# A change to a kernel

A Trainium2 kernel in Tile for eight cores. Each change is traced through the code before it is run; then its result is given, and at the end why.

## The inputs

From the reference program:

~~~python
kernel_name = 'mk_decoder_postln_d1_seqx_r4_9a6dfa'
~~~

The reference program's inputs, by name, type and shape, before any split over the cores:

~~~text
x: bfloat16 [16, 256, 512]
ctx_2048: bfloat16 [16, 256, 512]
L0_attn_Wq: bfloat16 [512, 512]
L0_attn_bq: bfloat16 [512]
L0_attn_Bq: bfloat16 [16, 512]
L0_attn_Aq: bfloat16 [512, 16]
L0_attn_Wk: bfloat16 [512, 512]
L0_attn_bk: bfloat16 [512]
L0_attn_Bk: bfloat16 [16, 512]
L0_attn_Ak: bfloat16 [512, 16]
L0_attn_Wv: bfloat16 [512, 512]
L0_attn_bv: bfloat16 [512]
L0_attn_Bv: bfloat16 [16, 512]
L0_attn_Av: bfloat16 [512, 16]
L0_attn_Wo: bfloat16 [512, 512]
L0_attn_bo: bfloat16 [512]
L0_attn_Bo: bfloat16 [16, 512]
L0_attn_Ao: bfloat16 [512, 16]
L0_xattn_decay: bfloat16 [1, 16, 1]
L0_ffn_w1: bfloat16 [2048, 512]
L0_ffn_b1: bfloat16 [2048]
L0_ffn_ln_g: bfloat16 [2048]
L0_ffn_ln_b: bfloat16 [2048]
L0_ffn_w2: bfloat16 [512, 2048]
L0_ffn_b2: bfloat16 [512]
~~~

## The kernel

This version passes the check below.

~~~python
from concourse import mybir
from concourse.masks import make_identity
CORES = ("core_a", "core_b", "hbm")
def input_shard_spec():
    return {
        "x": (CORES, None, None),
        "ctx_2048": (CORES, None, None),
        "L0_ffn_w1": (CORES, None),
        "L0_ffn_w2": (None, CORES),
    }
def kernel(tc, ins, outs):
    nc = tc.nc
    dt = mybir.dt
    BF, F32, F16 = dt.bfloat16, dt.float32, dt.float16
    A = mybir.AluOpType
    AF = mybir.ActivationFunctionType
    X = mybir.AxisListType.X
    V, S, G, T = nc.vector, nc.scalar, nc.gpsimd, nc.tensor
    EPS = 1e-5
    FMAX = 3.4028235e38
    ALL = [list(range(8))]
    out = outs[0]
    x, ctx = ins["x"], ins["ctx_2048"]
    W = {w: ins[f"L0_attn_W{w}"] for w in "qkvo"}
    bias = {w: ins[f"L0_attn_b{w}"] for w in "qkvo"}
    LB = {w: ins[f"L0_attn_B{w}"] for w in "qkvo"}
    LA = {w: ins[f"L0_attn_A{w}"] for w in "qkvo"}
    import contextlib
    def run(*gens):
        live = [[g, n, 0] for g, n in gens]
        while live:
            live.sort(key=lambda e: e[2])
            e = live[0]
            try:
                next(e[0])
                e[2] += 1.0 / e[1]
            except StopIteration:
                live.remove(e)
    class Pinned:
        def __init__(self, eng):
            self.eng, self.last, self.on = eng, None, True
        def __getattr__(self, name):
            f = getattr(self.eng, name)
            def call(*a, **k):
                if self.last is None or not self.on:
                    r = f(*a, **k)
                else:
                    with tc.issue_after(self.last):
                        r = f(*a, **k)
                self.last = r.ins
                return r
            return call
    T = Pinned(T)
    S = Pinned(S)
    V = Pinned(V)
    G = Pinned(G)
    S.on = V.on = G.on = False
    with contextlib.ExitStack() as es:
        sb = es.enter_context(tc.sbuf_pool(name="sb", bufs=1))
        wk = es.enter_context(tc.sbuf_pool(name="wk", bufs=2))
        st = es.enter_context(tc.sbuf_pool(name="st", bufs=4))
        ps = es.enter_context(tc.psum_pool(name="ps", bufs=1))
        es.enter_context(nc.allow_low_precision(reason="bf16 tiles"))
        NB4 = 11
        def b4(shape, dtype, name):
            return sb.tile(list(shape), dtype, tag="b4", bufs=NB4, name=name)
        def S1(shape=(128, 512), dtype=F32):
            return ps.tile(list(shape), dtype, tag="S", bufs=6, name="S")
        def pt(shape=(128, 4, 128), dtype=BF):
            return ps.tile(list(shape), dtype, tag="m", bufs=2, name="m")
        def acc(shape=(128, 512), dtype=F32):
            return ps.tile(list(shape), dtype, tag="S", bufs=6, name="S")
        def load(eng, shape, src, name, **kw):
            t_ = sb.tile(shape, BF, name=name, **kw)
            eng.dma_start(out=t_[:], in_=src)
            return t_
        xn, cn, Wn = [None, None], [None, None], {}
        Q1, Q2 = nc.sync, nc.gpsimd
        tok = lambda v: v.rearrange("(t p) d -> p t d", p=128)
        idb = sb.tile([128, 128], BF, name="idb")
        make_identity(nc, idb[:])
        Bm = b4((128, 4, 512), BF, "Bm")
        V.memset(Bm[:], 0.0)
        At = sb.tile([128, 4, 4, 32], BF, name="At")
        G.memset(At[:], 0.0)
        bq1 = sb.tile([128, 512], BF, name="bq1")
        G.memset(bq1[:], 0.0)
        b1r = sb.tile([128, 2048], BF, name="b1r")
        bv1 = sb.tile([128, 512], BF, name="bv1")
        V.memset(bv1[:], 0.0)
        bo1 = sb.tile([128, 512], BF, name="bo1")
        V.memset(bo1[:], 0.0)
        Ar = sb.tile([128, 4, 4, 16], BF, name="Ar")
        xn[0] = load(Q1, [128, 2, 512], tok(x[0]), "xn0")
        Wn["q"] = load(S, [128, 4, 512], tok(W["q"][:]), "Wnq", tag="b4", bufs=NB4)
        for i, w in enumerate("qkvo"):
            (S if i % 2 else Q1).dma_start(out=Ar[:, i], in_=LA[w][:].rearrange("(p t) r -> p t r", t=4))
        for i, w in enumerate("qkvo"):
            (S if i % 2 else Q1).dma_start(out=Bm[32 * i:32 * i + 16, i, :], in_=LB[w][:, :])
        Wn["k"] = load(Q1, [128, 4, 512], tok(W["k"][:]), "Wnk", tag="b4", bufs=NB4)
        Q1.dma_start(out=bq1[0:1, :], in_=bias["q"][:].partition_broadcast(1))
        w1n = load(Q1, [128, 2, 512], tok(ins["L0_ffn_w1"][:]), "w1n")
        w2n = load(Q1, [128, 4, 256], tok(ins["L0_ffn_w2"][:]), "w2n")
        xn[1] = load(Q1, [128, 2, 512], tok(x[1]), "xn1")
        Wn["v"] = load(Q1, [128, 4, 512], tok(W["v"][:]), "Wnv", tag="b4", bufs=NB4)
        rows = sb.tile([4, 128], BF, name="rows")
        Q1.dma_start(out=bv1[0:1, :], in_=bias["v"][:].partition_broadcast(1))
        dec = sb.tile([4, 4], BF, name="dec")
        Q1.dma_start(out=dec[:], in_=ins["L0_xattn_decay"][0].rearrange("(c g) u -> c (g u)", g=4))
        for b in range(2):
            cn[b] = load(Q1, [128, 2, 512], tok(ctx[b]), f"cn{b}")
        Wn["o"] = load(Q1, [128, 4, 512], tok(W["o"][:]), "Wno", tag="b4", bufs=NB4)
        Q1.dma_start(out=bo1[0:1, :], in_=bias["o"][:].partition_broadcast(1))
        b2b = load(Q1, [128, 512], ins["L0_ffn_b2"][:].partition_broadcast(128), "b2b")
        gb = load(Q1, [128, 2048], ins["L0_ffn_ln_g"][:].partition_broadcast(128), "gb")
        G.memset(b1r[:], 0.0)
        Q1.dma_start(out=b1r[0:1, :], in_=ins["L0_ffn_b1"][:].partition_broadcast(1))
        bb = load(Q1, [128, 2048], ins["L0_ffn_ln_b"][:].partition_broadcast(128), "bb")
        wz = sb.tile([128, 512], BF, name="wz")
        V.memset(wz[:], 0.0)
        def warm(n):
            p = S1()
            for _ in range(n):
                T.matmul(p[:], lhsT=wz[:, 0:128], rhs=wz[:], start=True, stop=True)
        idh = sb.tile([128, 128], F16, name="idh")
        V.tensor_copy(out=idh[:], in_=idb[:])
        ones = sb.tile([128, 128], F32, name="ones")
        V.memset(ones[:], 1.0)
        onesb = sb.tile([128, 256], BF, name="onesb")
        V.memset(onesb[:], 1.0)
        ias = []
        for t in range(4):
            ia = sb.tile([128, 128], BF, name=f"ia{t}")
            G.memset(ia[:], 0.0)
            ias.append(ia)
        ex = sb.tile([128, 2], F32, name="ex")
        V.memset(ex[:, 0:1], -0.5)
        V.memset(ex[:, 1:2], 0.5)
        c1536 = sb.tile([128, 1], F32, name="c1536")
        V.memset(c1536[:], 1536.0)
        cm1536 = sb.tile([128, 1], F32, name="cm1536")
        V.memset(cm1536[:], -1536.0)
        sel4 = sb.tile([128, 4], BF, name="sel4")
        V.tensor_reduce(out=sel4[:], in_=idb[:].rearrange("p (g c) -> p c g", c=32)[:, 0:4, :], axis=X, op=A.add)
        sel = sb.tile([128, 4, 128], BF, name="sel")
        V.tensor_copy(out=sel[:], in_=sel4[:].unsqueeze(2).to_broadcast([128, 4, 128]))
        mts, vas = [], []
        for b in range(2):
            mt = sb.tile([128, 2, 4, 32], BF, name=f"mt{b}")
            G.memset(mt[:], 0.0)
            mts.append(mt)
            va = sb.tile([128, 2, 16, 33], BF, name=f"va{b}")
            G.memset(va[:, :, :, 32:33], 1.0)
            vas.append(va)
        xT, WT, rp = [None, None], {}, [None] * 4
        qk = {}
        WG = {}
        def xpose(b):
            t_ = sb.tile([128, 4, 256], BF, name=f"xT{b}")
            xT[b] = t_
            for q in range(2):
                pb = pt()
                for c in range(4):
                    T.transpose(pb[:, c], xn[b][:, q, c * 128:(c + 1) * 128], idb[:])
                V.tensor_copy(out=t_[:, :, q * 128:(q + 1) * 128], in_=pb[:])
                yield
        ATt = sb.tile([128, 512], BF, name="ATt")
        def lora_a():
            for i in range(4):
                G.tensor_copy(out=At[:, :, i, 0:16], in_=Ar[:, i])
            pb = pt()
            for t_ in range(4):
                T.transpose(pb[:, t_], At[:, t_].rearrange("p w r -> p (w r)"), idb[:])
            V.tensor_scalar(out=ATt[:].rearrange("q (p t) -> q t p", t=4), in0=pb[:], scalar1=0.5, scalar2=None, op0=A.mult)
            yield
        LAST = {}
        def wprep(w):
            i = "qkvo".index(w)
            WT[w] = b4((128, 4, 512), F16, f"WT{w}")
            for d in range(4):
                pw_ = S1()
                for o in range(4):
                    T.matmul(pw_[:, o * 128:(o + 1) * 128], lhsT=Wn[w][:, o, d * 128:(d + 1) * 128], rhs=idb[:], start=(o == 0), stop=False, skip_group_check=True)
                LAST["pe"] = T.matmul(pw_[:], lhsT=Bm[:, i, d * 128:(d + 1) * 128], rhs=ATt[:], start=False, stop=True, skip_group_check=True).ins
                if d % 2 == 0 or w in "vo":
                    S.copy(out=WT[w][:, d], in_=pw_[:])
                else:
                    V.tensor_copy(out=WT[w][:, d], in_=pw_[:])
                yield
        def proj(b):
            for w in "qk":
                qk[w, b] = sb.tile([128, 4, 256], F16, name=f"{w}T{b}")
            for h2 in range(2):
                for w in "qk":
                    t_ = qk[w, b]
                    p = S1((128, 2, 256))
                    for oi in range(2):
                        o = 2 * h2 + oi
                        for d in range(4):
                            T.matmul(p[:, oi], lhsT=WT[w][:, d, o * 128:(o + 1) * 128], rhs=xT[b][:, d], start=(d == 0), stop=(d == 3 and w == "k"))
                        if w == "q":
                            T.matmul(p[:, oi], lhsT=bq1[:, o * 128:(o + 1) * 128], rhs=onesb[:], start=False, stop=True)
                    S.copy(out=t_[:, 2 * h2:2 * h2 + 2], in_=p[:])
                    yield
        def projv(b):
            for q in range(2):
                p = S1()
                for d in range(4):
                    T.matmul(p[:], lhsT=xT[b][:, d, q * 128:(q + 1) * 128], rhs=WT["v"][:, d], start=(d == 0), stop=False)
                T.matmul(p[:], lhsT=onesb[:, 0:128], rhs=bv1[:], start=False, stop=True)
                S.copy(out=vas[b][:, q, :, 0:32], in_=p[:].rearrange("p (h e) -> p h e", e=32))
                yield
        def absum():
            asum = sb.tile([128, 2], F32, name="asum")
            jk = wk.tile([128, 1024], BF, tag="u", bufs=4, name="jk")
            for i, wn in enumerate((w1n, w2n)):
                S.activation(out=jk[:], in_=wn[:].rearrange("p a b -> p (a b)"), func=AF.Abs, accum_out=asum[:, i:i + 1])
            p_ = pt((1, 2), F32)
            T.matmul(p_[:], lhsT=ones[:, 0:1], rhs=asum[:], start=True, stop=True)
            mysum = sb.tile([1, 2], F32, name="mysum")
            V.tensor_copy(out=mysum[:], in_=p_[:])
            allsum = sb.tile([1, 8, 2], F32, name="allsum")
            with tc.collective(replica_groups=ALL, shared_outs=[allsum[:]], sems=1) as cc:
                (s0,) = cc.sems
                cc.remote_dma_broadcast_einops(allsum[:], mysum[:], remote_sem=s0, repeat="R p f -> S p R f")
                cc.wait_inc(s0, 16, acquire=[allsum[:]])
            WG["sum"] = allsum
            yield
        def ternary():
            p_ = pt((128, 16), F32)
            T.matmul(p_[:], lhsT=ones[0:1, :], rhs=WG["sum"][:].rearrange("p r f -> p (r f)"), start=True, stop=True)
            mw = sb.tile([128, 2], F32, name="mw")
            V.tensor_reduce(out=mw[:], in_=p_[:].rearrange("p (r f) -> p f r", f=2), axis=X, op=A.add)
            V.tensor_scalar(out=mw[:], in0=mw[:], scalar1=1.0 / (2048 * 512), scalar2=1e-5, op0=A.mult, op1=A.max)
            thr = sb.tile([128, 2], F32, name="thr")
            V.tensor_scalar(out=thr[:], in0=mw[:], scalar1=0.5, scalar2=None, op0=A.mult)
            nthr = sb.tile([128, 2], F32, name="nthr")
            V.tensor_scalar(out=nthr[:], in0=mw[:], scalar1=-0.5, scalar2=None, op0=A.mult)
            mw127 = sb.tile([128, 2], F32, name="mw127")
            V.tensor_scalar(out=mw127[:], in0=mw[:], scalar1=1.0 / 127.0, scalar2=None, op0=A.mult)
            imw = sb.tile([128, 2], F32, name="imw")
            V.reciprocal(out=imw[:], in_=mw127[:])
            WG["mw127"], WG["imw"] = mw127, imw
            snd = b4((128, 2048), BF, "snd")
            ters = []
            for i, wn in enumerate((w1n, w2n)):
                wf = wn[:].rearrange("p a b -> p (a b)")
                neg = wk.tile([128, 1024], BF, tag="u", bufs=4, name="neg")
                G.tensor_scalar(out=neg[:], in0=wf, scalar1=nthr[:, i:i + 1], scalar2=None, op0=A.is_lt)
                ter = wk.tile([128, 1024], BF, tag="x2f", name="ter")
                G.tensor_scalar(out=ter[:], in0=wf, scalar1=thr[:, i:i + 1], scalar2=None, op0=A.is_gt)
                G.tensor_tensor(out=ter[:], in0=ter[:], in1=neg[:], op=A.subtract)
                ters.append(ter)
                yield
            for i, ter in enumerate(ters):
                pb = pt((128, 1024))
                for a in range(4 if i == 0 else 2):
                    for c in range(2 if i == 0 else 4):
                        src = ter[:, c * 512 + a * 128:c * 512 + a * 128 + 128] if i == 0 else ter[:, c * 256 + a * 128:c * 256 + a * 128 + 128]
                        o_ = (a * 256 + c * 128) if i == 0 else (a * 512 + c * 128)
                        T.transpose(pb[:, o_:o_ + 128], src, idb[:])
                S.copy(out=snd[:, i * 1024:(i + 1) * 1024], in_=pb[:])
                yield
            wg = sb.tile([128, 8, 2048], BF, name="wg")
            with tc.collective(replica_groups=ALL, shared_outs=[wg[:]], sems=1) as cc:
                (s0,) = cc.sems
                cc.remote_dma_broadcast_einops(wg[:], snd[:], remote_sem=s0, repeat="R p f -> S p R f")
                cc.wait_inc(s0, 16, acquire=[wg[:]])
            WG["wg"] = wg
            yield
        cols = sb.tile([128, 4], F32, name="cols")
        def decay_cols():
            with tc.issue_after(LAST["dve"]):
                V.tensor_copy(out=rows[:].rearrange("c (g r) -> c g r", r=32), in_=dec[:].unsqueeze(2).to_broadcast([4, 4, 32]))
            pb = pt((128, 4))
            T.transpose(pb[:], rows[:], idb[0:4, 0:4])
            V.tensor_copy(out=cols[:], in_=pb[:])
            yield
        sqs, rTs = {}, {}
        def recurA(b):
            sqT = sqs[b] = b4((128, 4, 256), F32, "sqT")
            for q in range(2):
                pb = pt()
                for c in range(4):
                    T.transpose(pb[:, c], cn[b][:, q, c * 128:(c + 1) * 128], idb[:])
                S.activation(out=sqT[:, :, q * 128:(q + 1) * 128], in_=pb[:], func=AF.Square, scale=2.0 ** -10)
                yield
        def recurB(b):
            rT = rTs[b] = b4((128, 4, 256), BF, "rT")
            for c in range(4):
                V.tensor_tensor_scan(out=rT[:, c], data0=cols[:, c:c + 1].to_broadcast([128, 256]), data1=sqs[b][:, c], initial=0.0, op0=A.mult, op1=A.add)
                if c % 2:
                    yield
            G.tensor_scalar(out=rT[:], in0=rT[:], scalar1=2.0 ** -20, scalar2=2.0 ** 50, op0=A.add, op1=A.min)
        def recurC(b):
            for q in range(2):
                pb = pt()
                for c in range(4):
                    T.transpose(pb[:, c], rTs[b][:, c, q * 128:(q + 1) * 128], idb[:])
                r_ = sb.tile([128, 512], BF, name=f"rp{b}{q}")
                S.copy(out=r_[:], in_=pb[:].rearrange("p a b -> p (a b)"))
                rp[2 * b + q] = r_
                yield
        mTs, ats = [None, None], {}
        def pass1(b, n):
            qT, kT, mt = qk["q", b], qk["k", b], mts[b]
            for c in range(4):
                for g0 in range(0, 4, n):
                    p1 = [S1((128, 2, 256)) for _ in range(n)]
                    for q in range(2):
                        for gi in range(n):
                            g = g0 + gi
                            LAST["pe"] = T.matmul(p1[gi][:, q], lhsT=qT[32 * g:32 * g + 32, c, q * 128:(q + 1) * 128], rhs=kT[32 * g:32 * g + 32, c], start=True, stop=True).ins
                    for gi in range(n):
                        LAST["dve"] = V.tensor_reduce(out=mt[:, :, g0 + gi, c], in_=p1[gi][:], axis=X, op=A.max).ins
                    yield
            mT = sb.tile([128, 256], BF, name=f"mT{b}")
            pb = pt((128, 256))
            for q in range(2):
                T.transpose(pb[:, q * 128:(q + 1) * 128], mt[:, q].rearrange("p g c -> p (g c)"), idb[:])
            V.tensor_scalar(out=mT[:], in0=pb[:], scalar1=-1.0, scalar2=None, op0=A.mult)
            mTs[b] = mT
            yield
        def pass2(b, split=False):
            qT, kT, mT = qk["q", b], qk["k", b], mTs[b]
            at = sb.tile([128, 2, 512], BF, name=f"at{b}")
            ats[b] = at
            def scores(c):
                p2 = [S1((128, 2, 256)) for _ in range(4)]
                for k in range(2):
                    for g in range(4):
                        T.matmul(p2[g][:, k], lhsT=kT[32 * g:32 * g + 32, c, k * 128:(k + 1) * 128], rhs=qT[32 * g:32 * g + 32, c], start=True, stop=False)
                    for g in range(4):
                        T.matmul(p2[g][:, k], lhsT=sel[32 * g:32 * g + 32, c], rhs=mT[32 * g:32 * g + 32, :], start=False, stop=True)
                PTs = []
                for g in range(4):
                    PT = wk.tile([128, 2, 256], BF, name="PT", bufs=8)
                    S.activation(out=PT[:], in_=p2[g][:], func=AF.Exp, scale=32.0 ** -0.5)
                    PTs.append(PT)
                return c, PTs
            def pv(c, PTs):
                po = pt((128, 2, 4, 33), F32)
                for g in range(4):
                    for q in range(2):
                        for k in range(2):
                            T.matmul(po[:, q, g], lhsT=PTs[g][:, k, q * 128:(q + 1) * 128], rhs=vas[b][:, k, 4 * c + g], start=(k == 0), stop=(k == 1))
                if split:
                    yield
                rz = st.tile([128, 2, 4], F32, name="rz")
                V.reciprocal(out=rz[:], in_=po[:, :, :, 32])
                LAST["tt", b, c] = V.tensor_tensor(out=at[:, :, c * 128:(c + 1) * 128].rearrange("p q (h e) -> p q h e", e=32), in0=po[:, :, :, 0:32], in1=rz[:].unsqueeze(3).to_broadcast([128, 2, 4, 32]), op=A.mult).ins
            late = None
            for c in range(4):
                now = scores(c)
                yield
                if late:
                    yield from pv(*late)
                    yield
                late = now
            yield from pv(*late)
            yield
        def pw(o_, i_, e_=0, n=1):
            G.tensor_tensor(out=o_, in0=i_, in1=ex[:, e_:e_ + n], op=A.pow)
        ents, hss = {}, {}
        def tiny(name, n=1):
            return st.tile([128, n], F32, name=name)
        def entry(b, q):
            t = 2 * b + q
            at = ats[b]
            pb = pt()
            for c in range(4):
                T.transpose(pb[:, c], at[:, q, c * 128:(c + 1) * 128], idb[:])
            yield
            oT = wk.tile([128, 4, 128], BF, name="oT")
            V.tensor_copy(out=oT[:], in_=pb[:])
            yield
            p1 = acc()
            for c in range(4):
                T.matmul(p1[:], lhsT=oT[:, c], rhs=WT["o"][:, c], start=(c == 0), stop=False)
            T.matmul(p1[:], lhsT=idb[:], rhs=xn[b][:, q], start=False, stop=False)
            T.matmul(p1[:], lhsT=onesb[:, 0:128], rhs=bo1[:], start=False, stop=True)
            u = wk.tile([128, 512], F32, tag="u", bufs=4, name="u")
            if t == 1:
                S.copy(out=u[:], in_=p1[:])
                p1 = u
            yield
            s6 = st.tile([128, 6], F32, name="s6a")
            V.bn_stats(out=s6[:], in_=p1[:])
            mv1 = tiny("mv1", 2)
            V.bn_aggr(out=mv1[:], in_=s6[:])
            V.scalar_tensor_tensor(out=u[:], in0=p1[:], scalar=mv1[:, 0:1], in1=rp[t][:], op0=A.subtract, op1=A.mult)
            yield
            e1 = tiny("e1")
            V.tensor_scalar(out=e1[:], in0=mv1[:, 1:2], scalar1=EPS, scalar2=2.0 ** -40, op0=A.add, op1=A.mult)
            s6b = st.tile([128, 6], F32, name="s6b")
            V.bn_stats(out=s6b[:], in_=u[:])
            mv2 = tiny("mv2", 2)
            V.bn_aggr(out=mv2[:], in_=s6b[:])
            yield
            e2 = tiny("e2", 2)
            V.tensor_scalar(out=e2[:, 0:1], in0=e1[:], scalar1=EPS, scalar2=mv2[:, 1:2], op0=A.mult, op1=A.add)
            ok = tiny("ok")
            V.tensor_scalar(out=ok[:], in0=e1[:], scalar1=FMAX / 512, scalar2=mv2[:, 1:2], op0=A.mult, op1=A.is_gt)
            V.tensor_scalar(out=e2[:, 1:2], in0=e2[:, 0:1], scalar1=EPS, scalar2=mv2[:, 1:2], op0=A.mult, op1=A.add)
            kk = tiny("kk", 2)
            G.tensor_tensor(out=kk[:], in0=e2[:], in1=ex[:, 0:1].to_broadcast([128, 2]), op=A.pow)
            v = u
            V.tensor_scalar(out=v[:], in0=u[:], scalar1=mv2[:, 0:1], scalar2=None, op0=A.subtract)
            yield
            m2 = tiny("m2")
            V.tensor_reduce(out=m2[:], in_=v[:], axis=X, op=A.max, apply_absolute_value=True)
            V.tensor_scalar(out=kk[:], in0=kk[:], scalar1=ok[:], scalar2=None, op0=A.mult)
            k2, kr = kk[:, 0:1], kk[:, 1:2]
            tt = tiny("tt")
            V.tensor_scalar(out=tt[:], in0=m2[:], scalar1=kr, scalar2=1e-5, op0=A.mult, op1=A.max)
            rt = tiny("rt")
            V.reciprocal(out=rt[:], in_=tt[:])
            sc = tiny("sc")
            V.tensor_scalar(out=sc[:], in0=rt[:], scalar1=kr, scalar2=127.0, op0=A.mult, op1=A.mult)
            qh = wk.tile([128, 512], F16, name="qh")
            S.activation(out=qh[:], in_=v[:], func=AF.Identity, bias=c1536[:], scale=sc[:])
            V.tensor_scalar(out=ias[t][:, 0:1], in0=rt[:], scalar1=WG["imw"][:, 0:1], scalar2=None, op0=A.mult)
            al = tiny("al")
            V.tensor_scalar(out=al[:], in0=tt[:], scalar1=WG["mw127"][:, 0:1], scalar2=None, op0=A.mult)
            ents[t] = (v, k2, al, qh)
            yield
        def entryT(t, act=False):
            v, k2, al, qh = ents[t]
            pq = pt((128, 5, 128), F16)
            ph = pq[:, 4].bitcast(BF)
            T.transpose(ph, ias[t][:], idb[:])
            for c in range(4):
                T.transpose(pq[:, c], qh[:, c * 128:(c + 1) * 128], idh[:])
            iaT = st.tile([128, 128], BF, name="iaT", bufs=2)
            (S.copy if act else V.tensor_copy)(out=iaT[:], in_=ph)
            qT = wk.tile([128, 4, 128], BF, name="q1T")
            if act:
                S.activation(out=qT[:], in_=pq[:, 0:4], func=AF.Identity, bias=cm1536[:], scale=1.0)
            else:
                V.tensor_scalar(out=qT[:], in0=pq[:, 0:4], scalar1=-1536.0, scalar2=None, op0=A.add)
            ents[t] = (None, al, iaT, qT)
            x2s[t] = (v, k2)
            yield
        x2s = {}
        def resid(t):
            v, k2 = x2s[t]
            x2 = rp[t]
            V.scalar_tensor_tensor(out=x2[:], in0=v[:], scalar=k2, in1=b2b[:], op0=A.mult, op1=A.add)
            ents[t] = (x2, *ents[t][1:])
        def mm1(t):
            x2, al, iaT, qT = ents[t]
            wg = WG["wg"]
            hs = sb.tile([128, 2048], BF, tag="b4", bufs=NB4, name=f"hs{t}")
            hss[t] = hs
            for c in range(4):
                p = S1()
                for d in range(4):
                    T.matmul(p[:], lhsT=qT[:, d], rhs=wg[:, 2 * c:2 * c + 2, d * 256:(d + 1) * 256], start=(d == 0), stop=False)
                T.matmul(p[:], lhsT=iaT[:], rhs=b1r[:, c * 512:(c + 1) * 512], start=False, stop=True)
                S.activation(out=hs[:, c * 512:(c + 1) * 512], in_=p[:], func=AF.Silu, scale=al[:])
                yield
        hh = {}
        M = {}
        def stG(t):
            m = M[t] = {}
            h = m["h"] = b4((128, 2048), BF, "h")
            sh = m["sh"] = tiny("sh")
            S.activation(out=h[:], in_=hss[t][:], func=AF.Gelu, accum_out=sh[:])
        def stQd(t):
            m = M[t]
            h = m["h"]
            mv = tiny("mvh", 2)
            s6 = st.tile([128, 4, 6], F32, name="s6h")
            for c in range(4):
                V.bn_stats(out=s6[:, c], in_=h[:, c * 512:(c + 1) * 512])
            V.bn_aggr(out=mv[:], in_=s6[:])
            va = tiny("va")
            V.tensor_scalar(out=va[:], in0=mv[:, 1:2], scalar1=EPS, scalar2=None, op0=A.add)
            rs = tiny("rs")
            pw(rs[:], va[:])
            m.update(mu=mv[:, 0:1], rs=rs)
        def stQa(t):
            m = M[t]
            sh2 = m["sh2"] = tiny("sh2")
            S.activation(out=hss[t][:], in_=m["h"][:], func=AF.Square, accum_out=sh2[:])
        def stQb(t):
            m = M[t]
            mut = tiny("mu")
            mu = mut[:]
            V.tensor_scalar(out=mu, in0=m["sh"][:], scalar1=1.0 / 2048, scalar2=None, op0=A.mult)
            mu2 = tiny("mu2")
            V.tensor_tensor(out=mu2[:], in0=mu, in1=mu, op=A.mult)
            va = tiny("va")
            V.scalar_tensor_tensor(out=va[:], in0=m["sh2"][:], scalar=1.0 / 2048, in1=mu2[:], op0=A.mult, op1=A.subtract)
            V.tensor_scalar(out=va[:], in0=va[:], scalar1=0.0, scalar2=EPS, op0=A.max, op1=A.add)
            rs = tiny("rs")
            pw(rs[:], va[:])
            m.update(mu=mu, rs=rs)
        def stY(t):
            m = M[t]
            y = m["y"] = m["h"]
            V.tensor_scalar(out=y[:], in0=m["h"][:], scalar1=m["mu"], scalar2=m["rs"][:], op0=A.subtract, op1=A.mult)
            yield
            V.tensor_tensor(out=y[:], in0=y[:], in1=gb[:], op=A.mult)
            yield
            V.tensor_tensor(out=y[:], in0=y[:], in1=bb[:], op=A.add)
            yield
        def stYa(t):
            m = M[t]
            nb = tiny("nb")
            V.tensor_scalar(out=nb[:], in0=m["mu"], scalar1=m["rs"][:], scalar2=-1.0, op0=A.mult, op1=A.mult)
            y = m["y"] = m["h"]
            S.activation(out=y[:], in_=m["h"][:], func=AF.Identity, bias=nb[:], scale=m["rs"][:])
        def stYb(t):
            y = M[t]["y"]
            V.tensor_tensor(out=y[:], in0=y[:], in1=gb[:], op=A.mult)
            yield
            V.tensor_tensor(out=y[:], in0=y[:], in1=bb[:], op=A.add)
            yield
        def stZ(t):
            m = M[t]
            m["y2"] = hss[t]
            sm = m["sm"] = tiny("sm", 2)
            S.activation(out=hss[t][:], in_=m["y"][:], func=AF.Square, accum_out=sm[:, 0:1])
        def stX(t):
            m = M[t]
            sm = m["sm"]
            V.tensor_scalar(out=m["y2"][:], in0=m["y2"][:], scalar1=1.0, scalar2=0.0, op0=A.mult, op1=A.max, accum_out=sm[:, 1:2])
            V.tensor_scalar(out=sm[:, 0:1], in0=sm[:, 0:1], scalar1=1.0 / 2048, scalar2=EPS, op0=A.mult, op1=A.add)
            rm = m["rm"] = tiny("rm", 2)
            pw(rm[:], sm[:], 0, 2)
        def stXd(t):
            m = M[t]
            rm = m["rm"] = tiny("rm", 2)
            V.tensor_reduce(out=rm[:, 1:2], in_=m["y"][:], axis=X, op=A.max, apply_absolute_value=True)
            sm = m["sm"]
            V.tensor_scalar(out=sm[:, 0:1], in0=sm[:, 0:1], scalar1=1.0 / 2048, scalar2=EPS, op0=A.mult, op1=A.add)
            pw(rm[:, 0:1], sm[:, 0:1])
        def stK(t):
            m = M[t]
            rm = m["rm"]
            t3 = tiny("t3")
            V.tensor_scalar(out=t3[:], in0=rm[:, 1:2], scalar1=rm[:, 0:1], scalar2=1e-5, op0=A.mult, op1=A.max)
            rt3 = tiny("rt3")
            V.reciprocal(out=rt3[:], in_=t3[:])
            f3 = tiny("f3")
            V.tensor_scalar(out=f3[:], in0=rt3[:], scalar1=rm[:, 0:1], scalar2=127.0, op0=A.mult, op1=A.mult)
            m["q3"] = b4((128, 2048), F16, "q3")
            V.tensor_scalar(out=m["q3"][:], in0=m["y"][:], scalar1=f3[:], scalar2=1536.0, op0=A.mult, op1=A.add)
            rbe = tiny("rbe")
            V.tensor_scalar(out=rbe[:], in0=rt3[:], scalar1=WG["imw"][:, 1:2], scalar2=None, op0=A.mult)
            eb = m["eb"] = tiny("eb")
            V.tensor_scalar(out=eb[:], in0=rbe[:], scalar1=rbe[:], scalar2=EPS, op0=A.mult, op1=A.mult)
            x2 = ents[t][0]
            V.tensor_scalar(out=x2[:], in0=x2[:], scalar1=rbe[:], scalar2=None, op0=A.mult)
        def stD(t, acts=(False, False)):
            m = M[t]
            qT = m["qT"] = b4((128, 16, 128), BF, "q3T")
            for c8 in range(2):
                pq = pt((128, 8, 128), F16)
                for c in range(8):
                    T.transpose(pq[:, c], m["q3"][:, (c8 * 8 + c) * 128:(c8 * 8 + c + 1) * 128], idh[:])
                if acts[c8]:
                    S.activation(out=qT[:, c8 * 8:c8 * 8 + 8], in_=pq[:], func=AF.Identity, bias=cm1536[:], scale=1.0)
                else:
                    V.tensor_scalar(out=qT[:, c8 * 8:c8 * 8 + 8], in0=pq[:], scalar1=-1536.0, scalar2=None, op0=A.add)
        def stM(t):
            m = M[t]
            wg = WG["wg"]
            p4 = m["p4"] = acc()
            for i in range(16):
                r, j = i // 2, i % 2
                T.matmul(p4[:], lhsT=m["qT"][:, i], rhs=wg[:, r, 1024 + j * 512:1536 + j * 512], start=(i == 0), stop=False)
                if i % 4 == 3 and i < 15:
                    yield
            T.matmul(p4[:], lhsT=idb[:], rhs=ents[t][0][:], start=False, stop=True)
            yield
        def stE(t, mine):
            m = M[t]
            p4 = m["p4"]
            s6 = st.tile([128, 6], F32, name="s6c")
            V.bn_stats(out=s6[:], in_=p4[:])
            mv = tiny("mv4", 2)
            V.bn_aggr(out=mv[:], in_=s6[:])
            e4 = tiny("e4")
            V.tensor_scalar(out=e4[:], in0=mv[:, 1:2], scalar1=m["eb"][:], scalar2=None, op0=A.add)
            k4 = tiny("k4")
            pw(k4[:], e4[:])
            yield
            V.tensor_scalar(out=mine, in0=p4[:], scalar1=mv[:, 0:1], scalar2=k4[:], op0=A.subtract, op1=A.mult)
            yield
        mn = [sb.tile([128, 512], BF, name=f"mine{t}") for t in range(4)]
        def send(cc, t):
            b, q = t // 2, t % 2
            o_ = out[:, q * 128:(q + 1) * 128, :].rearrange("(r b) p d -> b p r d", b=2)[b]
            n = 2 if t >= 2 else 1
            w = 512 // n
            for i in range(n):
                cut = slice(i * w, (i + 1) * w)
                with tc.issue_after(G.last):
                    cc.remote_dma_broadcast_einops(every[:, t, :, cut], mn[t][:, cut], remote_sem=cc.sems[t + i + (t == 3)], repeat="R p f -> S p R f")
                G.last = nc.cur_bb.bb.instructions[-1]
            for i in range(n):
                cut = slice(i * w, (i + 1) * w)
                cc.wait_inc(cc.sems[t + i + (t == 3)], 16, acquire=[every[:, t, :, cut]])
                nc.sync.dma_start(out=o_[:, :, cut], in_=every[:, t, :, cut])
            yield
        def seq(*gs):
            for g in gs:
                yield from g
        def adv(g, n=1):
            for _ in range(n):
                if next(g, 0) == 0:
                    break
        def full(*gs):
            for g in gs:
                for _ in g:
                    pass
        warm(10)
        run((seq(xpose(0), lora_a(), wprep("q"), wprep("k")), 1))
        with tc.issue_after(LAST["pe"]):
            run((absum(), 1))
        def adv(g, n=1):
            for _ in range(n):
                if next(g, 0) == 0:
                    break
        def full(*gs):
            for g in gs:
                for _ in g:
                    pass
        pj, p1 = proj(0), pass1(0, 4)
        adv(pj, 2)
        adv(p1)
        adv(pj, 2)
        te, pv1, wo, pj1 = ternary(), projv(1), wprep("o"), proj(1)
        adv(p1)
        full(xpose(1), wprep("v"))
        with tc.issue_after(LAST["dve"]):
            adv(te, 2)
        adv(p1)
        full(projv(0), recurA(0))
        adv(pj1, 2)
        adv(p1)
        adv(pj1, 2)
        full(decay_cols(), p1)
        p2, p1 = pass2(0), pass1(1, 2)
        rb, ra, rc = recurB(0), recurA(1), recurC(0)
        for c in range(4):
            adv(p2)
            adv(p1)
            if c == 0:
                adv(ra)
                adv(pv1)
                full(rb)
            else:
                adv(p2)
                if c == 2:
                    adv(rc)
                adv(wo)
            adv(p1)
            if c == 1:
                adv(ra)
                adv(te)
            if c == 2:
                adv(rc)
            if c == 2:
                adv(te)
            if c == 3:
                adv(wo)
        full(te)
        full(recurB(1))
        rc = recurC(1)
        adv(p2)
        S.on, S.last = True, None
        V.on, V.last = True, None
        p2, e0, e1 = pass2(1, True), entry(0, 0), entry(0, 1)
        full(pv1)
        full(p1)
        adv(e0)
        adv(e1)
        adv(e0)
        adv(e1)
        adv(p2)
        adv(e0)
        adv(p2)
        adv(e1)
        adv(p2)
        adv(e0, 3)
        adv(p2)
        adv(p2)
        adv(p2)
        adv(e1)
        adv(p2)
        adv(p2)
        f0, f1 = entry(1, 0), entry(1, 1)
        adv(p2)
        adv(p2)
        adv(p2)
        adv(p2)
        jt = tiny("jt")
        S.activation(out=jt[:], in_=c1536[:], func=AF.Silu)
        adv(f0)
        adv(f1)
        adv(f0)
        adv(f1)
        adv(f0)
        adv(f1)
        adv(e0)
        full(entryT(0, True))
        m1 = [mm1(t) for t in range(4)]
        adv(rc)
        adv(e1, 3)
        adv(m1[0])
        full(rc)
        adv(m1[0])
        full(entryT(1, True))
        adv(f0)
        adv(m1[0])
        adv(f1)
        adv(m1[0])
        adv(f0, 2)
        adv(m1[1])
        adv(f1)
        adv(m1[1])
        adv(f0)
        adv(f1)
        adv(m1[1])
        adv(f1)
        full(m1[1])
        full(entryT(2))
        every = sb.tile([128, 4, 8, 512], BF, name="every")
        with tc.collective(replica_groups=ALL, shared_outs=[every[:]], sems=6) as cc:
            G.on, G.last = True, None
            full(entryT(3))
            stG(0)
            for t in range(3):
                resid(t)
            stQd(0)
            resid(3)
            stG(1)
            stQa(1)
            y0, y1, y2, y3 = stY(0), stY(1), stY(2), stY(3)
            m0, mm_1, mm_2, mm_3 = [stM(t) for t in range(4)]
            es_ = [stE(t, mn[t][:]) for t in range(4)]
            y0, y1, y2, y3 = stY(0), stY(1), stY(2), stY(3)
            m0, mm_1, mm_2, mm_3 = [stM(t) for t in range(4)]
            es_ = [stE(t, mn[t][:]) for t in range(4)]
            full(m1[2])
            adv(y0, 2)
            stQb(1)
            full(y0)
            stZ(0)
            full(m1[3])
            warm(17)
            adv(y1, 2)
            stX(0)
            full(y1)
            stZ(1)
            stG(2)
            stK(0)
            stQa(2)
            stD(0)
            full(m0)
            stX(1)
            stG(3)
            stK(1)
            stQa(3)
            stQb(2)
            stD(1)
            full(mm_1)
            warm(10)
            adv(y2, 2)
            adv(es_[0])
            full(y2)
            stZ(2)
            adv(es_[0])
            full(send(cc, 0))
            stQb(3)
            adv(es_[1])
            adv(y3)
            stX(2)
            adv(es_[1])
            full(send(cc, 1))
            adv(y3)
            stK(2)
            full(y3)
            stD(2, (True, False))
            stZ(3)
            stXd(3)
            full(mm_2)
            stK(3)
            adv(es_[2])
            stD(3, (True, False))
            full(mm_3)
            full(es_[2])
            full(send(cc, 2))
            full(es_[3])
            full(send(cc, 3))
~~~

## The check

Each version is built for the chip and then run in the instruction-level simulator with its race detector on. The run must end, and the outputs must be finite and agree with the reference within bounds. A version can fail by a data race, a semaphore race, a deadlock, NaN or inf, wrong values, a read of memory that it has not written, or a refusal by the build. The simulator fills memory that was never written with NaN and refuses most reads of bytes that still belong to an earlier tile. Tile gives a tile its slot at its first write; tiles of one tag take their slots in the order in which the code first writes them, while other ready work may be reordered; a deadlock over slots is found when the kernel is built.

## Change 1, to the kernel above

~~~diff
--- before.py
+++ after.py
@@ -361,6 +361,8 @@
             yield
         def pw(o_, i_, e_=0, n=1):
             G.tensor_tensor(out=o_, in0=i_, in1=ex[:, e_:e_ + n], op=A.pow)
+        def rsq(o_, i_, eps):
+            G.tensor_scalar(out=o_, in0=i_, scalar1=eps, scalar2=-0.5, op0=A.add, op1=A.pow)
         ents, hss = {}, {}
         def tiny(name, n=1):
             return st.tile([128, n], F32, name=name)
@@ -474,28 +476,30 @@
             for c in range(4):
                 V.bn_stats(out=s6[:, c], in_=h[:, c * 512:(c + 1) * 512])
             V.bn_aggr(out=mv[:], in_=s6[:])
-            va = tiny("va")
-            V.tensor_scalar(out=va[:], in0=mv[:, 1:2], scalar1=EPS, scalar2=None, op0=A.add)
             rs = tiny("rs")
-            pw(rs[:], va[:])
+            rsq(rs[:], mv[:, 1:2], EPS)
             m.update(mu=mv[:, 0:1], rs=rs)
         def stQa(t):
             m = M[t]
             sh2 = m["sh2"] = tiny("sh2")
             S.activation(out=hss[t][:], in_=m["h"][:], func=AF.Square, accum_out=sh2[:])
-        def stQb(t):
+        def stQm(t):
             m = M[t]
             mut = tiny("mu")
             mu = mut[:]
             V.tensor_scalar(out=mu, in0=m["sh"][:], scalar1=1.0 / 2048, scalar2=None, op0=A.mult)
             mu2 = tiny("mu2")
             V.tensor_tensor(out=mu2[:], in0=mu, in1=mu, op=A.mult)
+            m.update(mu=mu, mu2=mu2)
+        def stQb(t):
+            m = M[t]
+            mu2 = m["mu2"]
             va = tiny("va")
             V.scalar_tensor_tensor(out=va[:], in0=m["sh2"][:], scalar=1.0 / 2048, in1=mu2[:], op0=A.mult, op1=A.subtract)
             V.tensor_scalar(out=va[:], in0=va[:], scalar1=0.0, scalar2=EPS, op0=A.max, op1=A.add)
             rs = tiny("rs")
             pw(rs[:], va[:])
-            m.update(mu=mu, rs=rs)
+            m.update(rs=rs)
         def stY(t):
             m = M[t]
             y = m["y"] = m["h"]
@@ -521,34 +525,32 @@
             m = M[t]
             m["y2"] = hss[t]
             sm = m["sm"] = tiny("sm", 2)
-            S.activation(out=hss[t][:], in_=m["y"][:], func=AF.Square, accum_out=sm[:, 0:1])
+            S.activation(out=hss[t][:], in_=m["y"][:], func=AF.Square, scale=2048.0 ** -0.5, accum_out=sm[:, 0:1])
+            rm = m["rm"] = tiny("rm", 2)
+            rsq(rm[:, 0:1], sm[:, 0:1], EPS)
         def stX(t):
             m = M[t]
             sm = m["sm"]
-            V.tensor_scalar(out=m["y2"][:], in0=m["y2"][:], scalar1=1.0, scalar2=0.0, op0=A.mult, op1=A.max, accum_out=sm[:, 1:2])
-            V.tensor_scalar(out=sm[:, 0:1], in0=sm[:, 0:1], scalar1=1.0 / 2048, scalar2=EPS, op0=A.mult, op1=A.add)
-            rm = m["rm"] = tiny("rm", 2)
-            pw(rm[:], sm[:], 0, 2)
+            V.tensor_scalar(out=m["y2"][:], in0=m["y2"][:], scalar1=2048.0, scalar2=0.0, op0=A.mult, op1=A.max, accum_out=sm[:, 1:2])
+            pw(m["rm"][:, 1:2], sm[:, 1:2], 1)
         def stXd(t):
             m = M[t]
-            rm = m["rm"] = tiny("rm", 2)
-            V.tensor_reduce(out=rm[:, 1:2], in_=m["y"][:], axis=X, op=A.max, apply_absolute_value=True)
-            sm = m["sm"]
-            V.tensor_scalar(out=sm[:, 0:1], in0=sm[:, 0:1], scalar1=1.0 / 2048, scalar2=EPS, op0=A.mult, op1=A.add)
-            pw(rm[:, 0:1], sm[:, 0:1])
+            V.tensor_reduce(out=m["rm"][:, 1:2], in_=m["y"][:], axis=X, op=A.max, apply_absolute_value=True)
         def stK(t):
             m = M[t]
             rm = m["rm"]
             t3 = tiny("t3")
             V.tensor_scalar(out=t3[:], in0=rm[:, 1:2], scalar1=rm[:, 0:1], scalar2=1e-5, op0=A.mult, op1=A.max)
-            rt3 = tiny("rt3")
+            rt3 = m["rt3"] = tiny("rt3")
             V.reciprocal(out=rt3[:], in_=t3[:])
             f3 = tiny("f3")
             V.tensor_scalar(out=f3[:], in0=rt3[:], scalar1=rm[:, 0:1], scalar2=127.0, op0=A.mult, op1=A.mult)
             m["q3"] = b4((128, 2048), F16, "q3")
             V.tensor_scalar(out=m["q3"][:], in0=m["y"][:], scalar1=f3[:], scalar2=1536.0, op0=A.mult, op1=A.add)
+        def stB(t):
+            m = M[t]
             rbe = tiny("rbe")
-            V.tensor_scalar(out=rbe[:], in0=rt3[:], scalar1=WG["imw"][:, 1:2], scalar2=None, op0=A.mult)
+            V.tensor_scalar(out=rbe[:], in0=m["rt3"][:], scalar1=WG["imw"][:, 1:2], scalar2=None, op0=A.mult)
             eb = m["eb"] = tiny("eb")
             V.tensor_scalar(out=eb[:], in0=rbe[:], scalar1=rbe[:], scalar2=EPS, op0=A.mult, op1=A.mult)
             x2 = ents[t][0]
@@ -582,12 +584,13 @@
             V.bn_stats(out=s6[:], in_=p4[:])
             mv = tiny("mv4", 2)
             V.bn_aggr(out=mv[:], in_=s6[:])
-            e4 = tiny("e4")
-            V.tensor_scalar(out=e4[:], in0=mv[:, 1:2], scalar1=m["eb"][:], scalar2=None, op0=A.add)
             k4 = tiny("k4")
-            pw(k4[:], e4[:])
-            yield
-            V.tensor_scalar(out=mine, in0=p4[:], scalar1=mv[:, 0:1], scalar2=k4[:], op0=A.subtract, op1=A.mult)
+            rsq(k4[:], mv[:, 1:2], m["eb"][:])
+            yield
+            n = 2 if t == 3 else 1
+            w = 512 // n
+            for i in range(n):
+                V.tensor_scalar(out=mine[:, i * w:(i + 1) * w], in0=p4[:, i * w:(i + 1) * w], scalar1=mv[:, 0:1], scalar2=k4[:], op0=A.subtract, op1=A.mult)
             yield
         mn = [sb.tile([128, 512], BF, name=f"mine{t}") for t in range(4)]
         def send(cc, t):
@@ -746,6 +749,7 @@
             m0, mm_1, mm_2, mm_3 = [stM(t) for t in range(4)]
             es_ = [stE(t, mn[t][:]) for t in range(4)]
             full(m1[2])
+            stQm(1)
             adv(y0, 2)
             stQb(1)
             full(y0)
@@ -758,18 +762,23 @@
             stZ(1)
             stG(2)
             stK(0)
+            stB(0)
             stQa(2)
+            stX(1)
             stD(0)
             full(m0)
-            stX(1)
             stG(3)
             stK(1)
+            stQm(2)
+            stB(1)
             stQa(3)
+            stD(1)
             stQb(2)
-            stD(1)
             full(mm_1)
-            warm(10)
-            adv(y2, 2)
+            warm(18)
+            adv(y2)
+            stQm(3)
+            adv(y2)
             adv(es_[0])
             full(y2)
             stZ(2)
@@ -777,20 +786,23 @@
             full(send(cc, 0))
             stQb(3)
             adv(es_[1])
-            adv(y3)
+            stYa(3)
+            y3 = stYb(3)
             stX(2)
             adv(es_[1])
             full(send(cc, 1))
+            stK(2)
             adv(y3)
-            stK(2)
+            stD(2, (False, True))
+            stB(2)
             full(y3)
-            stD(2, (True, False))
             stZ(3)
             stXd(3)
             full(mm_2)
             stK(3)
+            stD(3, (False, True))
+            stB(3)
             adv(es_[2])
-            stD(3, (True, False))
             full(mm_3)
             full(es_[2])
             full(send(cc, 2))
~~~

### Trace

1. Hunks in order.
 - `rsq` is new: a GpSimd `tensor_scalar`, add then pow -0.5.
 - `stQd` replaces `va` plus `pw` with `rsq`.
 - `stQb` is split: `stQm` writes `mu` and `mu2`, and `stQb` writes `va` and `rs`.
 - `stZ` scales the Square by 2048^-0.5, allocates `rm` and writes `rm[:, 0:1]`.
 - `stX` multiplies by 2048 and takes the root of column 1 only. `stXd` writes column 1 only.
 - `stK` stores `rt3`; `stB` takes over `rbe`, `eb` and the scaling of `x2`.
 - `stE` drops `e4`, uses `rsq` with `m["eb"]`, and writes `mine` of t=3 in two halves.
 - The driver adds `stQm`, `stB` and `stYa(3)`/`stYb(3)`, has `warm(18)` in place of `warm(10)`, moves `stX(1)`, `stD(1)` and `stK(2)`, and moves `stD(2)` and `stD(3)` and changes their `acts`.

2. Is `rsq` legal? Its inputs are `mv[:, 1:2]` and `sm[:, 0:1]`, its outputs `rs`, `rm` and `k4`; all are fp32 SBUF tiles from `st`. No operand is in PSUM, which GpSimd could not reach. The kernel already runs `G.tensor_scalar` with a pointer scalar (`nthr[:, i:i + 1]`), and `A.pow` on GpSimd in `pw`. The combination of pow with an immediate in `tensor_scalar` is new, and the Trainium skill does not say whether it is refused. This remains a small residue.

3. Is the arithmetic of `stZ` and `stX` the same? Square of y·2048^-0.5 is y²/2048, and its accumulator is the mean of y². `rsq` then gives (mean + EPS)^-0.5, as the removed V line and `pw` column 0 gave. The bf16 scratch holds y²/2048; `stX` multiplies by 2048, takes max with 0 and reduces by max, giving max y². `pw(m["rm"][:, 1:2], sm[:, 1:2], 1)` selects `ex[:, 1:2]`, which is 0.5. The result is max|y| with one bf16 rounding, as before.

4. Who writes `rm` before `stK`? For t=0, 1 and 2, column 0 comes from `stZ` and column 1 from `stX`. For t=3, `stZ(3)` precedes `stXd(3)`, which writes column 1 on V. Every `stK(t)` follows both in code, so both columns are written and Tile draws the G-to-V dependency.

5. Is `mu` defined for each reader? `stQd(0)` sets mu and rs for t=0. `stQm(1)` follows `stG(1)`, and `stQb(1)` follows it. `stQm(2)` follows `stG(2)` and precedes `stQb(2)`; the first `adv(y2)` comes later. `stQm(3)` is between the two y2 advances, after `stG(3)`. `stQb(3)` then reads `m["mu2"]` and updates only rs, leaving mu in the dictionary. The new `stYa(3)` comes after both, so its lookups `m["mu"]` and `m["rs"]` resolve.

6. Does replacing `y3` lose work? The old call was `adv(y3)` of `stY(3)`; that generator was not yet started, since generators run nothing before their first `next`. `stYa(3)` computes h·rs − mu·rs on S. The two remaining steps of `stYb` multiply by `gb` and add `bb`: one at `adv(y3)`, the other at `full(y3)`. `stZ(3)` follows the latter. The value equals that of `stY`, and the earlier Square read of h3 in `stQa(3)` sits ahead of it on S.

7. Is the `x2` scaling ahead of its matmul? The last matmul of `stM` reads `ents[t][0]`, and it is traced inside `full(...)`. `stB(0)` precedes `full(m0)`, `stB(1)` precedes `full(mm_1)`, `stB(2)` precedes `full(mm_2)`, and `stB(3)` precedes `full(mm_3)`. `m["eb"]` is written by the same function, before the first `adv(es_[t])` each time. `m["rt3"]` is from the preceding `stK(t)`.

8. Can the pinned queues and slots lock? The tail order of `b4` first writes is hs0, hs1 (h0 and h1 falling after), hs2, hs3, h2, q3_0, qT0, h3, q3_1, qT1, q3_2, qT2, q3_3, qT3. The moves leave it unchanged. That is 16 tiles over 11 slots, so the last five need releases. By then hs0 (last read `stX(0)`), h0 (`stK(0)`), hs1 (now an earlier `stX(1)`), h1 (`stK(1)`) and q3_0 (`stD(0)`) all have last readers ahead of the claims or independent of them. qT1 needs only one, and hs0 is done at `stX(0)`. `stX(1)` ahead of `stD(0)` on V waits for `stZ(1)`, which S has before `stG(2)`; nothing there needs `stD(0)`.

9. Tiny tags: `rm`, `sm`, `rt3`, `rs` and `k4` each get four allocations over four slots; `mu` and `mu2` get three. Tag `nb` appears with one allocation while tag `e4` disappears, with the same shape, so the space does not grow.

10. Does the G order form a cycle with the sends? G runs the rsq of k4_0, the rsq of `stZ(2)`, send 0, the pw of `stQb(3)`, the rsq of k4_1, the pw of `stX(2)`, send 1, then the rsq of `stZ(3)`, the rsq of k4_2, send 2 and the rsq of k4_3. The `stZ(2)` entry waits for S, which waits for y2 on V; y2 is pinned ahead of the V write of `mine0`, so send 0 is only later. On V, `nb` waits for rs3 on G, and that waits for `va` of `stQb(3)`, earlier on V. For `stX(2)`, V needs `stZ(2)` from S, already ahead of `stYa(3)`. No loop appears.

11. Do the S halves of `stD` with `(False, True)` block? For t=2, V drains the first `m` bank and S the second; two slots cover both. S then takes `stZ(3)`, which needs V's last y3 step after `stB(2)`, and that needs `rt3`, `imw` and `x2`, all written earlier. For t=3 the S half follows `stZ(3)`, whose input is complete.

12. PSUM `S` tag: p4_0, p4_1, the `warm` tile, p4_2 and p4_3 are five of six, and mm1 tiles are released by their Silu reads. `warm(18)` only lengthens writes to one tile with start and stop both set.

13. The halves of `mine` at t=3 are columns 0-255 and 256-511, matching the send cuts with w=256. The semaphores stay 2 and 3 for t=2, and 4 and 5 for t=3, each awaited at 16 once, so no wait is met by a second increment.

14. Weighing: the riskiest new access is `rm`, now filled by two functions, and it is closed by `stZ` preceding `stX`/`stXd` and `stK` for every t. The remaining doubt is builder acceptance of pow in the GpSimd `tensor_scalar`. A pass is forecast.

Verdict before the run: it passes the check (chance of passing: 84 in 100).

### Result

The version was refused by the build.

~~~text
AssertionError: tensor_scalar on nc.gpsimd: op0=add and op1=pow must each be one of bypass, add, subtract, mult, max, min, is_equal, is_gt, is_ge, is_le, is_lt, the Pool engine's TENSOR_SCALAR op set (neuron-cc: NCC_IXCG966 "Instruction engine check failed (Pool)"; a bit-vector op pair is a Vector-engine-only form there, NCC_IBIR766). not_equal and the bit-vector ops run on nc.vector.tensor_scalar; divide, pow, mod and abs_max on neither engine's tensor_scalar
~~~

## Trying a fix

The build refuses a `tensor_scalar` on `nc.gpsimd` with op0=add and op1=pow, because pow is outside the Pool engine's listed set for that instruction. The line is the body of the new `rsq`, `op0=A.add, op1=A.pow`. Step 2 of the trace left this pairing open; the kernel's earlier `A.pow` sits in `pw` and in `entry`, each time in a `tensor_tensor`. All three callers, `stQd`, `stZ` and `stE`, reach the line, and the message also rules out pow in the Vector engine's `tensor_scalar`. A repair can add eps, immediate or `m["eb"][:]`, with an allowed op and take the power by the form already in use. Doing so inside `rsq` mends every caller and keeps the work on GpSimd, where the change put it.

~~~diff
--- before.py
+++ after.py
@@ -363,5 +363,6 @@
             G.tensor_tensor(out=o_, in0=i_, in1=ex[:, e_:e_ + n], op=A.pow)
         def rsq(o_, i_, eps):
-            G.tensor_scalar(out=o_, in0=i_, scalar1=eps, scalar2=-0.5, op0=A.add, op1=A.pow)
+            G.tensor_scalar(out=o_, in0=i_, scalar1=eps, scalar2=None, op0=A.add)
+            pw(o_, o_)
         ents, hss = {}, {}
         def tiny(name, n=1):
~~~

Add is in the listed set, and `pw` takes exponent -0.5 from `ex[:, 0:1]` in a form that built before. The in-place power touches one column on the same partitions, like the in-place subtract on `ter`, and Tile orders the two steps. No tile or slot is added; GpSimd gains one instruction per call, next to the first in its pinned order. The remaining risk is a second fault in the reordered driver, since this refusal stopped the build early. Chance of passing: 88 in 100.

The patched version passed the check.

The pass confirms that the build accepts the add on GpSimd followed by `pw`, and that no second fault stood behind the refusal in this check; the patched version was not run on a chip. The patch cures the fault for the check. It gives up only the fusion of add and power into one instruction: the sum now passes through the output tile, and the rest of the change stays. No other printed line has the refused pair.

## Why change 1 failed

Each of the two operators of a `tensor_scalar` must be in the set that the issuing engine allows for that instruction; the build's message is the source of the rule. Before the change these lines were protected because the sum and the power were separate instructions: a Vector `tensor_scalar` for the sum, and the GpSimd `tensor_tensor` in `pw` for the power.

On a chip. The build refuses this version, so no program exists and nothing reaches a chip.

The trace in hindsight. Step 2 went wrong. It saw that "The combination of pow with an immediate in `tensor_scalar` is new", then left it as a small residue, and step 14 forecast a pass over it. It weighed two legal precedents as if they combined: `G.tensor_scalar` with a pointer scalar in `ternary`, and `A.pow` in the `G.tensor_tensor` of `pw`. Legality goes with the instruction and the operator together. The printed code gave a hint: every `pow` of the passing kernel goes through `tensor_tensor` against the tile `ex`, and `stQd` spent a separate Vector add on `EPS` before it. The explicit list appears only in the message.

The later steps argued values, slots and order for a program that was refused before it could run. The patched version, which keeps the change's new driver order, passed, so the residue was the one point that decided the verdict.

To carry over. When a change fuses two operations into one `tensor_scalar`, check each operator against the set that the issuing engine allows for that instruction. That GpSimd accepts `pow` in `tensor_tensor` says nothing about `tensor_scalar`, where the message rules it out on GpSimd and on the Vector engine.
